# A change to a kernel

A Trainium2 kernel in raw Bass. Each change is traced through the code before it is run; then its result is given, and at the end why.

## The inputs

From the reference program:

~~~python
kernel_name = 'mk_prb_d2_jaxref_r8_b1c2cc'
~~~

The reference program's inputs, by name, type and shape:

~~~text
L0_attn_x: float32 [8, 256, 256]
L0_attn_W: float32 [256, 256]
L0_attn_lam_logit: float32 [4]
L0_attn_eta: float32 [4]
L0_attn_gamma: float32 [256]
L0_attn_beta: float32 [256]
L0_ffn_Wg: float32 [8, 256, 256]
L0_ffn_Wu: float32 [8, 256, 256]
L0_ffn_Wd: float32 [8, 256, 256]
L0_ffn_Ga: float32 [2, 256, 64]
L0_ffn_Gb: float32 [2, 64, 256]
L0_ffn_Ua: float32 [2, 256, 64]
L0_ffn_Ub: float32 [2, 64, 256]
L0_ffn_Da: float32 [2, 256, 64]
L0_ffn_Db: float32 [2, 64, 256]
L0_ffn_Wr: float32 [256, 8]
L0_ffn_temperature: float32 [1]
L1_attn_Wr: float32 [256, 256]
L1_attn_Wk: float32 [256, 256]
L1_attn_Wv: float32 [256, 256]
L1_attn_Wo: float32 [256, 256]
L1_attn_decay: float32 [256]
L1_attn_gn_weight: float32 [256]
L1_attn_gn_bias: float32 [256]
L1_ffn_gate_w: float32 [8, 256]
L1_ffn_expert_w: float32 [8, 256, 256]
L1_ffn_expert_b: float32 [8, 256]
~~~

## The kernel

This version passes the check below. Parts that the changes do not touch are left out, as marked.

~~~python
import math
from contextlib import ExitStack
import numpy as np
import concourse.bass as bass
from concourse import mybir
from concourse.alu_op_type import AluOpType as ALU
F32 = mybir.dt.float32
F32R = mybir.dt.float32r
I32 = mybir.dt.int32
U32 = mybir.dt.uint32
ACT = mybir.ActivationFunctionType
AX = mybir.AxisListType
P = 128
BATCH, TIME, D = 8, 256, 256
E = 8
RANK = 64
LORA = 6
KC = D // P
GB = 2
GT = GB * TIME
TILES = GT // P
GROUPS = BATCH // GB
SCAN_STEP = 5
SCANS = 4
PAIRS = E // 2
JOBS = PAIRS * TILES
BIAS_ROWS = (0, 32, 64)
BIAS_K = 96
LN_EPS = 1e-5
GN_EPS = 1e-5
CENTER = 1.0 / math.e
LOWER = 0.5 - math.log(4.0 / 3.0)
LOWER_LOGIT = math.log(LOWER / (1.0 - LOWER))
ORDER = (2, 3, 4, 0, 1, 5, 6, 7)
NAMES = [f"gate{ORDER[0]}", f"up{ORDER[0]}"]
for _s in range(1, E):
    NAMES += [f"gate{ORDER[_s]}", f"up{ORDER[_s]}", f"down{ORDER[_s - 1]}"]
# ... lines 38 to 40 left out
WHERE = {name: n for n, name in enumerate(NAMES)}
MATS = len(NAMES)
WHOLE = slice(0, TILES)
HALVES = (slice(0, TILES // 2), slice(TILES // 2, TILES))
FIRST = 2
LORA_NAMES = ("gate0", "up0", "gate1", "up1", "down0", "down1")
CHUNKS = ((0, 1), (1, 2), (2, 4), (4, 5), (5, 8), (8, 10), (10, 13), (13, 17), (17, 21), (21, 25), (25, 28),
          (28, 32), (32, 36), (36, 37))
CHUNK_OF = {n: c for c, (first, end) in enumerate(CHUNKS) for n in range(first, end)}
assert sorted(CHUNK_OF) == list(range(MATS))
HIGH_BY = (7, 10, 13, 19, 24, 28, 32, MATS)
WARMUPS = 24
SMALL = 2 * KC * E + 2 * SCANS + 1 + 3 * KC
class Chain:
    def __init__(self, eng, sem):
        self.eng, self.sem, self.count = eng, sem, 0
    def __call__(self, instruction):
        self.count += 1
        instruction.then_inc(self.sem, 1)
        self.eng.wait_ge(self.sem, self.count)
def build(nc, x, weights, lora_gu, lora_down, small, bias, gamma_row, beta_row, out):
    ctx = ExitStack()
    with ctx:
        def sb(name, shape, dt=F32):
            return ctx.enter_context(nc.sbuf_tensor(name, shape, dt))
        def sem(name):
            return ctx.enter_context(nc.semaphore(name))
        w_hi = sb("w_hi", [P, MATS, KC, D], F32R)
# ... lines 69 to 75 left out
        beta = sb("beta", [P, D])
# ... lines 77 to 80 left out
        temp = small_in[:, 2 * KC * E + 2 * SCANS:2 * KC * E + 2 * SCANS + 1]
# ... lines 82 to 111 left out
        stats0 = sb("stats0", [P, TILES, 6])
        mv0 = sb("mv0", [P, TILES, 2])
        rstd0 = sb("rstd0", [P, TILES])
        stats_h = sb("stats_h", [P, TILES, 6])
        mv_h = sb("mv_h", [P, TILES, 2])
        rstd_h = sb("rstd_h", [P, TILES])
        shift_h = sb("shift_h", [P, TILES])
# ... lines 119 to 125 left out
        rstd_g = sb("rstd_g", [P, GB])
        gain_g = sb("gain_g", [P, KC, GB])
        shift_g = sb("shift_g", [P, KC, GB])
        newton = sb("newton", [P, 3, TILES])
        logit0 = sb("logit0", [P, TILES, E])
        th0 = sb("th0", [P, TILES, E])
        dist = sb("dist", [P, TILES, E])
# ... lines 133 to 149 left out
        G0, U0, G1, U1, D0, D1, M0, M1 = [
            ctx.enter_context(nc.psum_tensor(n, [P, 512], F32))
            for n in ("G0", "U0", "G1", "U1", "D0", "D1", "M0", "M1")]
        GU = [G0, U0, G1, U1]
        DN = [D0, D1]
        MT = [M0, M1]
        LORA_PS = [D0, D1, M0, M1, M0, M1]
        LORA_FACTORS = [(gu_factors, 0), (gu_factors, 0), (gu_factors, RANK), (gu_factors, RANK),
                        (down_factors, 0), (down_factors, 0)]
        chunk_loaded = [sem(f"chunk_loaded{n}") for n in range(len(CHUNKS))]
        lora_gu_loaded = [sem(f"lora_gu_loaded{e}") for e in range(2)]
        lora_down_loaded = sem("lora_down_loaded")
        small_loaded = sem("small_loaded")
        warm_made = sem("warm_made")
        first_normed = sem("first_normed")
        shift_first = sem("shift_first")
        beta_loaded = sem("beta_loaded")
        gamma_loaded = sem("gamma_loaded")
        bias_loaded = sem("bias_loaded")
# ... lines 169 to 177 left out
        lora_ps = sem("lora_ps")
        lora_added = sem("lora_added")
        high_ready = sem("high_ready")
        first_ready = sem("first_ready")
        rest_ready = sem("rest_ready")
        chain_setup = sem("chain_setup")
        chain_front = sem("chain_front")
        chain_scan = sem("chain_scan")
        logit0_ps = sem("logit0_ps")
        logit0_ready = sem("logit0_ready")
        chain_back = sem("chain_back")
        xn_ready = sem("xn_ready")
# ... lines 190 to 197 left out
        scan_stats_ready = sem("scan_stats_ready")
# ... lines 199 to 205 left out
        mid_ready = sem("mid_ready")
        mid_hi_ready = sem("mid_hi_ready")
        mid_lo_ready = sem("mid_lo_ready")
        down_ps = sem("down_ps")
        down_added = sem("down_added")
        yn_ready = sem("yn_ready")
# ... lines 212 to 218 left out
        gates_ready = sem("gates_ready")
# ... lines 220 to 234 left out
        def at(g, per, n):
            return g * per + n
        def w_at(tile, name, k, cols=slice(0, D)):
            return tile[:, WHERE[name], k, cols]
        def load_x(eng, g, half):
            rows = x[bass.ds(g * GT + half * 2 * P, 2 * P), :]
            eng.dma_start(xres[:, 2 * half:2 * half + 2, :], rows.rearrange("(t p) d -> p t d", p=P))\
                .then_inc(x_loaded[half], 16)
        def halves_of(bank):
            return bank[:, :].rearrange("p (n d) -> p n d", n=2)
        block = ctx.enter_context(nc.Block())
        @block.sync
        def _(sp):
            def load_chunk(c):
                first, end = CHUNKS[c]
                sp.dma_start(w_raw[:, first:end, :], weights[:, first:end, :]).then_inc(chunk_loaded[c], 16)
            def load_gu(e):
                rows = slice(e * RANK, (e + 1) * RANK)
                sp.dma_start(gu_factors[rows, :, :], lora_gu[rows, :, :]).then_inc(lora_gu_loaded[e], 16)
            sp.sem_inc(stored, 16 * TILES)
            sp.sem_inc(result_ready, TILES)
            load_x(sp, 0, 0)
            for c in range(3):
                load_chunk(c)
            load_gu(0)
            for c in range(3, 5):
                load_chunk(c)
            sp.dma_start(beta[:, :], beta_row[:, :].partition_broadcast(P)).then_inc(beta_loaded, 16)
            load_chunk(5)
            load_gu(1)
            load_chunk(6)
            sp.dma_start(down_factors[:, :, :], lora_down[:, :, :]).then_inc(lora_down_loaded, 16)
            sp.wait_ge(bias_made, 1)
            for row in BIAS_ROWS:
                sp.dma_start(bias_raw[row:row + E, :], bias[:, :]).then_inc(bias_loaded, 16)
            for c in range(7, len(CHUNKS)):
                load_chunk(c)
            sp.wait_ge(toep_made, 1)
            sp.dma_start(gamma[:, :], gamma_row[:, :].partition_broadcast(P)).then_inc(gamma_loaded, 16)
            def group(g):
                for t in range(TILES):
                    sp.wait_ge(result_ready, at(g, TILES, t + 1) + TILES)
                    sp.dma_start(out[bass.ds(g * GT + t * P, P), :], ln[:, t, :]).then_inc(stored, 16)
            for g in range(GROUPS):
                group(g)
            sp.wait_ge(stored, 16 * TILES * (GROUPS + 1))
        @block.gpsimd
        def _(pool):
# ... lines 283 to 286 left out
            nc.gpsimd.memset(bias_raw[:, :], 0.0).then_inc(bias_made, 1)
            pool.wait_ge(const_made, 3)
            nc.gpsimd.affine_select(out=ident[:, :], in_=ident[:, :], compare_op=ALU.not_equal, fill=1.0,
                                    base=0, pattern=[[-1, P]], channel_multiplier=1).then_inc(const_made, 1)
            nc.gpsimd.affine_select(out=carry_gain[:, 0, :], in_=carry_gain[:, 0, :],
                                    compare_op=ALU.not_equal, fill=1.0, base=0, pattern=[[-1, TIME]],
                                    channel_multiplier=1).then_inc(const_made, 1)
            def add_beta(g):
                pool.wait_ge(xn_ready, at(g, TILES, TILES))
                if g == 0:
                    pool.wait_ge(first_normed, 2)
                for t in range(TILES):
                    last = nc.gpsimd.tensor_tensor(xres[:, t, :], xres[:, t, :], beta[:, :], ALU.add)
                last.then_inc(beta_added, 1)
            def split_low(first, end):
                for n in range(first, end):
                    pool.wait_ge(high_ready, n + 1)
                    flat = w_lo[:, n, :, :].rearrange("p k d -> p (k d)")
                    nc.gpsimd.tensor_tensor(flat, w_raw[:, n, :],
                                            w_hi[:, n, :, :].rearrange("p k d -> p (k d)").bitcast(F32),
                                            ALU.subtract).then_inc(rest_ready, 1)
            pool.wait_ge(xn_ready, TILES)
            split_low(2, 4)
            pool.wait_ge(toep_made, 1)
            split_low(4, 5)
            pool.wait_ge(beta_loaded, 16)
            add_beta(0)
            split_low(5, 6)
            pool.wait_ge(mid_ready, at(0, 2 * E, 2 * 1 + 2))
            split_low(6, 8)
            pool.wait_ge(routed, 1)
            split_low(8, 10)
            pool.wait_ge(mid_ready, at(0, 2 * E, 2 * 2 + 1))
            split_low(10, 12)
            def split_behind(e, first, middle, end):
                pool.wait_ge(mid_ready, at(0, 2 * E, 2 * e + 1))
                split_low(first, middle)
                pool.wait_ge(mid_lo_ready, at(0, 2 * E, 2 * e + 2))
                split_low(middle, end)
            split_behind(3, 12, 13, 17)
            split_behind(4, 17, 19, 20)
            split_behind(5, 20, 22, 26)
            pool.wait_ge(bias_loaded, 16 * 3)
            nc.gpsimd.tensor_copy(bias_w[:, :], bias_raw[0:BIAS_K, :]).then_inc(bias_made, 1)
            pool.wait_ge(bias_made, 2)
            row = BIAS_ROWS[1]
            nc.gpsimd.tensor_tensor(bias_w[row:row + E, :], bias_raw[row:row + E, :],
                                    bias_w[row:row + E, :].bitcast(F32), ALU.subtract).then_inc(bias_made, 1)
            pool.wait_ge(bias_made, 3)
            nc.gpsimd.memset(mean_w, 1.0 / P).then_inc(bias_made, 1)
            pool.wait_ge(mid_ready, at(0, 2 * E, 2 * 6 + 1))
            split_low(26, 29)
            pool.wait_ge(scan_stats_ready, 1)
            split_low(29, 30)
            def scan_add(g):
                pool.wait_ge(gamma_loaded, 16)
                for t in range(TILES):
                    pool.wait_ge(scan_normed, at(g, TILES, t + 1))
                    nc.gpsimd.tensor_tensor(scan_part[:, t, :], scan_part[:, t, :], gamma[:, :], ALU.mult)\
                        .then_inc(scan_scaled, 1)
                pool.wait_ge(down_added, at(g, 2 * E, 2 * SCAN_STEP + 2))
                for t in range(TILES):
                    pool.wait_ge(scan_scaled, at(g, TILES, t + 1))
                    nc.gpsimd.tensor_tensor(acc[:, t, :], acc[:, t, :], scan_part[:, t, :], ALU.add)\
                        .then_inc(scan_added, 1)
            def att_low(g):
                for c in range(KC):
                    pool.wait_ge(att_hi_ready, at(g, KC, c + 1))
                    nc.gpsimd.tensor_tensor(att_lo[:, c, :], ln[:, 2 * c:2 * c + 2, :].rearrange("p b t -> p (b t)"),
                                            att_hi[:, c, :].bitcast(F32), ALU.subtract).then_inc(att_lo_ready, 1)
            for g in range(GROUPS):
                if 0 < g < GROUPS - 1:
                    add_beta(g + 1)
                scan_add(g)
                if g == 0:
                    pool.wait_ge(gates_ready, 1)
                    split_low(30, 32)
                    pool.wait_ge(gain_ready, 1)
                    split_low(32, 36)
                    add_beta(1)
                    split_low(36, MATS)
                att_low(g)
        @block.tensor
        def _(pe):
            def need(name):
                n = WHERE[name] + 1
                if n <= FIRST:
                    pe.wait_ge(first_ready, n)
                else:
                    pe.wait_ge(rest_ready, n - FIRST)
            def passes(out_ap, pairs, first=True, last=True):
                n = 0
                for a_hi, a_lo, b_hi, b_lo in pairs:
                    for a, b in ((a_hi, b_hi), (a_hi, b_lo), (a_lo, b_hi)):
                        ins = nc.tensor.matmul(out_ap, a, b, start=(first and n == 0),
                                               stop=(last and n == 3 * len(pairs) - 1))
                        n += 1
                return ins
            def lora(i):
                src, row = LORA_FACTORS[i]
                a, b = src[row:row + RANK, 2 * (i % 2), :], src[row:row + RANK, 2 * (i % 2) + 1, :]
                for k in range(KC):
                    ins = nc.tensor.matmul(LORA_PS[i][:, k * D:(k + 1) * D], a[:, k * P:(k + 1) * P], b,
                                           start=True, stop=True)
                ins.then_inc(lora_ps, 1)
            def transpose_x(g):
                for k in range(KC):
                    for t in range(TILES):
                        if k == 0:
                            pe.wait_ge(xn_ready, at(g, TILES, t + 1))
                            if g == 0 and t >= 2:
                                pe.wait_ge(first_normed, t - 1)
                        ins = nc.tensor.transpose(MT[k][:, t * P:(t + 1) * P], ln[:, t, k * P:(k + 1) * P],
                                                  ident[:, :])
                    ins.then_inc(xT_ps, 1)
            def router(bank, layer, hi, lo, done):
                for t in range(TILES):
                    cols = slice(t * P, (t + 1) * P)
                    for n, (part, k) in enumerate([(part, k) for part in (hi, lo) for k in range(KC)]):
                        ins = nc.tensor.matmul(bank[:, t * 2 * E:(t + 1) * 2 * E], part[:, k, cols],
                                               routers[:, layer, k, :, :].rearrange("p a e -> p (a e)"),
                                               start=n == 0, stop=n == 2 * KC - 1)
                ins.then_inc(done, 1)
# ... lines 410 to 418 left out
            def scan(g):
                pe.wait_ge(z_lo_ready, at(g, GB, GB))
                now = (toep_hi[:, 0:P], toep_lo[:, 0:P])
                before = (toep_hi[:, P:TIME], toep_lo[:, P:TIME])
                passes(M0[:, :], [(*now, yT_hi[:, 0, :], yT_lo[:, 0, :])]).then_inc(h_ps, 1)
                passes(M1[:, :], [(*before, yT_hi[:, 0, :], yT_lo[:, 0, :]),
                                  (*now, yT_hi[:, 1, :], yT_lo[:, 1, :])]).then_inc(h_ps, 1)
            def first_gate_up():
                for up in range(2):
# ... lines 428 to 431 left out
                        pe.wait_ge(xT_hi_ready, k + 1)
                        nc.tensor.matmul(GU[up][:, :], w_hi[:, n, k, cols], xT_hi[:, k, :], start=k == 0, stop=False)
                    for k in range(KC):
                        pe.wait_ge(first_ready, n + 1)
                        nc.tensor.matmul(GU[up][:, :], w_lo[:, n, k, cols], xT_hi[:, k, :], start=False, stop=False)
                    for k in range(KC):
                        pe.wait_ge(xT_lo_ready, k + 1)
# ... lines 439 to 441 left out
            def gate_up(g, e, chunks=range(KC)):
                for q in [2 * c + up for c in chunks for up in range(2)]:
                    c, up = q // 2, q % 2
                    if e:
                        pe.wait_ge(mid_ready if up else silu_ready, at(g, 2 * E, 2 * (e - 1) + c + 1))
                    name = f"{'up' if up else 'gate'}{ORDER[e]}"
                    if c == 0:
                        need(name)
                    passes(GU[q][:, :], [(w_at(w_hi, name, k, slice(c * P, (c + 1) * P)),
                                          w_at(w_lo, name, k, slice(c * P, (c + 1) * P)),
                                          xT_hi[:, k, :], xT_lo[:, k, :]) for k in range(KC)])\
                        .then_inc(gu_ps, 1)
# ... lines 454 to 473 left out
            def logits(g, parts=1):
                pe.wait_ge(yT_lo_ready, at(g, KC, KC * parts))
                router(M1, 1, yT_hi, yT_lo, logit1_ps)
# ... lines 477 to 509 left out
            def transpose_gates(g):
                pe.wait_ge(gates_ready, at(g, 1, 1))
                for t in range(TILES):
                    ins = nc.tensor.transpose(D0[0:BIAS_K, t * P:(t + 1) * P], gates_wide[:, t, :], ident[:, :])
                ins.then_inc(gatesT_ps, 1)
# ... lines 515 to 533 left out
            gate_up(0, 0, [1])
            pe.wait_ge(routers_ready, 1)
            router(M0, 0, xT_hi, xT_lo, logit0_ps)
            pe.wait_ge(lora_gu_loaded[0], 16)
            for i in (0, 1):
                lora(i)
            def group(g, nxt):
                for e in range(1, E):
                    gate_up(g, e)
                    if e == SCAN_STEP + 1:
                        scan(g)
                    if g == 0 and e == 1:
                        pe.wait_ge(lora_gu_loaded[1], 16)
                        pe.wait_ge(logit0_ready, 1)
                        for i in (2, 3):
                            lora(i)
                        pe.wait_ge(lora_added, 2)
                    if g == 0 and e == 2:
                        pe.wait_ge(lora_down_loaded, 16)
                        pe.wait_ge(lora_added, 4)
                        for i in (4, 5):
                            lora(i)
                    if e == 1:
                        pe.wait_ge(logit0_ready, at(g, 1, 1))
                        pe.wait_ge(result_ready, at(g, TILES, 0) + TILES)
                    down(g, e - 1)
# ... lines 560 to 608 left out
        def _(act):
            def copy(o, i):
                return nc.scalar.activation(o, i, ACT.Copy)
            act.dma_start(small_in[:, :], small[:, :]).then_inc(small_loaded, 16)
            load_x(act, 0, 1)
            def high(n):
                if NAMES[n] in LORA_NAMES:
                    act.wait_ge(lora_added, LORA_NAMES.index(NAMES[n]) + 1)
                else:
                    act.wait_ge(chunk_loaded[CHUNK_OF[n]], 16)
                copy(w_hi[:, n, :, :].rearrange("p k d -> p (k d)"), w_raw[:, n, :]).then_inc(high_ready, 1)
            def x_high(g):
                for k in range(KC):
                    act.wait_ge(xT_ps, at(g, KC, k + 1))
                    copy(xT_hi[:, k, :], MT[k][:, :]).then_inc(xT_hi_ready, 1)
            def z_high(g):
                for b in range(GB):
                    act.wait_ge(z_ps, at(g, GB, b + 1))
                    copy(z_hi[:, :, b, :], halves_of(MT[b])).then_inc(z_hi_ready, 1)
            def silu(g, e, c, mid_used=True):
                act.wait_ge(gu_ps, at(g, 4 * E, 4 * e + 2 * c + 1))
                if mid_used:
                    act.wait_ge(mid_lo_ready, at(g, 2 * E, 2 * (e - 1) + c + 1 if e else 0))
                nc.scalar.activation(mid[:, c, :], GU[2 * c][:, :], ACT.Silu).then_inc(silu_ready, 1)
            def mid_high(g, e, c):
                act.wait_ge(mid_ready, at(g, 2 * E, 2 * e + c + 1))
                copy(mid_hi[:, e % 2, c, :], mid[:, c, :]).then_inc(mid_hi_ready, 1)
            def route_start(g):
                act.wait_ge(logit0_ready, at(g, 1, 1))
                nc.scalar.activation(th0[:, :, :], logit0[:, :, :], ACT.Tanh, scale=0.5).then_inc(route_act, 1)
# ... lines 639 to 644 left out
            def scan_norm(g):
                act.wait_ge(scan_stats_ready, at(g, 1, 1))
                for t in range(TILES):
                    nc.scalar.activation(scan_part[:, t, :], MT[t % 2][:, (t // 2) * D:(t // 2 + 1) * D],
                                         ACT.Identity, scale=rstd_h[:, t:t + 1], bias=shift_h[:, t:t + 1])\
                        .then_inc(scan_normed, 1)
            def first_norm():
                act.wait_ge(shift_first, 1)
                for t in (2, 3):
                    nc.scalar.activation(ln[:, t, :], xres[:, t, :], ACT.Identity, scale=rstd0[:, t:t + 1],
                                         bias=shift_h[:, t:t + 1]).then_inc(first_normed, 1)
            act.wait_ge(small_loaded, 16)
            nc.scalar.activation(lam[:, 0, :], lam[:, 0, :], ACT.Tanh, scale=0.5).then_inc(lam_tanh, 1)
            nc.scalar.activation(decay, decay, ACT.Tanh, scale=0.5).then_inc(decay_tanh, 1)
            high(0)
            high(1)
            first_norm()
            high(2)
            x_high(0)
            high(3)
# ... lines 665 to 679 left out
            def group(g, nxt, split_weights=False):
                for e in range(2 if split_weights else 1, E):
                    if e == SCAN_STEP + 2:
                        scan_norm(g)
                    silu(g, e, 0)
                    silu(g, e, 1)
                    for c in range(KC):
                        mid_high(g, e, c)
                    if split_weights:
                        for n in range(HIGH_BY[e - 1], HIGH_BY[e]):
                            high(n)
                    if e == 2 and nxt is not None:
                        act.wait_ge(down_added, at(g, 2 * E, 2))
                        for half in range(2):
                            load_x(act, nxt, half)
                    if e == SCAN_STEP:
                        z_high(g)
                if nxt is not None:
                    x_high(nxt)
                    silu(nxt, 0, 0)
                for part, tiles in enumerate([WHOLE] if nxt is not None else HALVES):
                    cols = slice(tiles.start * P, tiles.stop * P)
                    for k in range(KC):
                        act.wait_ge(yT_ps, at(g, KC, KC * part + k + 1))
                        copy(yT_hi[:, k, cols], MT[k][:, cols]).then_inc(yT_hi_ready, 1)
                if nxt is not None:
                    mid_high(nxt, 0, 0)
                    route_start(nxt)
                    silu(nxt, 0, 1)
                    mid_high(nxt, 0, 1)
                def tanh_r(c, mid_used, parts=1):
                    act.wait_ge(rkv_ps, at(g, 6, 3 * c + 1 + 6 * (parts - 1)))
                    act.wait_ge(mid_lo_ready, mid_used)
                    nc.scalar.activation(mid[:, c, :], GU[2 * c][:, :], ACT.Tanh, scale=0.5)\
                        .then_inc(r_ready, 1)
                def tanh_gap():
                    act.wait_ge(gap_ready, at(g, 1, 1))
                    nc.scalar.activation(th1[:, :], gap[:, :], ACT.Tanh, scale=0.5).then_inc(th1_ready, 1)
                if nxt is not None:
                    tanh_r(0, at(nxt, 2 * E, 1))
                    tanh_gap()
                    route_exp(nxt)
                    tanh_r(1, at(nxt, 2 * E, 2))
                else:
                    for c in range(KC):
                        tanh_r(c, at(g, 2 * E, 2 * E), parts=2)
                    tanh_gap()
                act.wait_ge(gatesT_ps, at(g, 1, 1))
                copy(gatesT[:, :], D0[0:BIAS_K, :]).then_inc(gatesT_ready, 1)
                act.wait_ge(gain_ready, at(g, 1, 1))
                for c in range(KC):
                    for b in range(GB):
                        nc.scalar.activation(att[:, c, b, :], att[:, c, b, :], ACT.Identity,
                                             scale=gain_g[:, c, b:b + 1], bias=shift_g[:, c, b:b + 1])\
                            .then_inc(normed, 1)
                for c in range(KC):
                    act.wait_ge(normed, at(g, 4, GB * (c + 1)))
                    copy(att_hi[:, c, :], ln[:, 2 * c:2 * c + 2, :].rearrange("p b t -> p (b t)"))\
                        .then_inc(att_hi_ready, 1)
# ... lines 739 to 741 left out
        def _(dve):
# ... lines 743 to 747 left out
            def carry_wait():
                v.memset(carrier[:, :], 0.0)
            def rsqrt(link, y, var, eps, n):
                w, t, q = [newton[:, i, 0:n] for i in range(3)]
                link(v.tensor_scalar(w, var, eps, None, ALU.add))
                link(v.tensor_scalar(y.bitcast(I32), w.bitcast(I32), -0.5, float(0x5F3759DF), ALU.mult, ALU.add))
                link(v.tensor_tensor(t, y, w, ALU.mult))
                link(v.tensor_tensor(t, t, y, ALU.mult))
                link(v.scalar_tensor_tensor(q, t, -10.0 / 3.0, t, ALU.add, ALU.mult))
                link(v.scalar_tensor_tensor(y, q, 5.0, y, ALU.add, ALU.mult))
                link(v.tensor_tensor(t, y, w, ALU.mult))
                link(v.scalar_tensor_tensor(q, t, -0.5 * 0.375 ** 3, y, ALU.mult, ALU.mult))
                link(v.scalar_tensor_tensor(y, q, 1.5 * 0.375, y, ALU.add, ALU.mult))
            def norm_stats(link, tiles, stats, mv, rstd):
                for t in range(TILES):
                    ins = v.bn_stats(stats[:, t, :], tiles[t])
                norm_end(link, ins, stats, mv, rstd)
            def norm_end(link, last_stats, stats, mv, rstd, tiles=WHOLE):
                link(last_stats)
                carry_wait()
                for t in range(tiles.start, tiles.stop):
                    ins = v.bn_aggr(mv[:, t, :], stats[:, t, :])
                link(ins)
                rsqrt(link, rstd[:, tiles], mv[:, tiles, 1], LN_EPS, tiles.stop - tiles.start)
            def low(o, i, hi):
                return v.tensor_tensor(o, i, hi.bitcast(F32), ALU.subtract)
            def x_stats(g):
                for t in range(TILES):
                    if t % 2 == 0:
                        dve.wait_ge(x_loaded[t // 2], at(g, 16, 16))
                    ins = v.bn_stats(stats0[:, t, :], xres[:, t, :])
                return ins
            def x_norm(g, last_stats):
                norm_end(front, last_stats, stats0, mv0, rstd0)
                if g == 0:
                    v.scalar_tensor_tensor(shift_h[:, :], mv0[:, :, 0], -1.0, rstd0[:, :], ALU.mult, ALU.mult)\
                        .then_inc(shift_first, 1)
                for t in range(2 if g == 0 else TILES):
                    v.tensor_scalar(ln[:, t, :], xres[:, t, :], mv0[:, t, 0:1], rstd0[:, t:t + 1],
                                    ALU.subtract, ALU.mult).then_inc(xn_ready, TILES - 1 if g == 0 and t else 1)
            def x_low(g):
                for k in range(KC):
                    dve.wait_ge(xT_hi_ready, at(g, KC, k + 1))
                    low(xT_lo[:, k, :], MT[k][:, :], xT_hi[:, k, :]).then_inc(xT_lo_ready, 1)
            def z_low(g):
                for b in range(GB):
                    dve.wait_ge(z_hi_ready, at(g, GB, b + 1))
                    low(z_lo[:, :, b, :], halves_of(MT[b]), z_hi[:, :, b, :]).then_inc(z_lo_ready, 1)
# ... lines 796 to 814 left out
            def per_tile(a):
                return a.unsqueeze(2).broadcast_to([P, TILES, E])
            def route_start(g, bank=D0):
                dve.wait_ge(logit0_ps, at(g, 1, 1))
                front(v.tensor_scalar(halves[:, :, :, :].rearrange("p t a e -> p (t a e)"),
                                      bank[:, 0:TILES * 2 * E], inv_temp[:, 0:1], None, ALU.mult))
                v.tensor_tensor(logit0[:, :, :], halves[:, :, 0, :], halves[:, :, 1, :], ALU.add)\
                    .then_inc(logit0_ready, 1)
                dve.wait_ge(logit0_ready, at(g, 1, 1))
                front(v.tensor_scalar(zone[:, :, :], logit0[:, :, :], LOWER_LOGIT, None, ALU.is_ge))
                front(v.scalar_tensor_tensor(zone[:, :, :], logit0[:, :, :], 0.0, zone[:, :, :],
                                             ALU.is_le, ALU.mult))
            def route_middle(g):
                dve.wait_ge(route_act, at(g, 3, 1))
                front(v.tensor_scalar(dist[:, :, :], th0[:, :, :], 0.5, 0.5 - CENTER, ALU.mult, ALU.add))
                v.scalar_tensor_tensor(dist[:, :, :], dist[:, :, :], -1.0, dist[:, :, :], ALU.mult, ALU.max)\
                    .then_inc(route_dve, 1)
# ... lines 832 to 847 left out
                def norm(row):
                    front(v.tensor_reduce(sums[:, :], row, AX.X, ALU.add))
                    front(v.tensor_scalar(sums[:, :], sums[:, :], 1e-8, None, ALU.max))
                    front(v.reciprocal(sums[:, :], sums[:, :]))
# ... lines 852 to 864 left out
            def mid_mul(g, e, chunks=range(KC)):
                for c in chunks:
                    dve.wait_ge(silu_ready, at(g, 2 * E, 2 * e + c + 1))
                    dve.wait_ge(gu_ps, at(g, 4 * E, 4 * e + 2 * c + 2))
                    v.tensor_tensor(mid[:, c, :], mid[:, c, :], GU[2 * c + 1][:, :], ALU.mult)\
                        .then_inc(mid_ready, 1)
            def mid_low(g, e, chunks=range(KC)):
                for c in chunks:
                    dve.wait_ge(mid_hi_ready, at(g, 2 * E, 2 * e + c + 1))
                    low(mid_lo[:, e % 2, c, :], mid[:, c, :], mid_hi[:, e % 2, c, :]).then_inc(mid_lo_ready, 1)
# ... lines 875 to 982 left out
            def make_scan_matrix(scans):
                if 0 in scans:
                    dve.wait_ge(lam_tanh, 1)
                    dve.wait_ge(const_made, 5)
                    setup(v.tensor_scalar(lam[:, 0, :], lam[:, 0, :], 0.5, 0.5, ALU.mult, ALU.add))
                unit, run = carry_gain[:, 0, :], carry_gain[:, 1, :]
                for k in scans:
                    setup(v.tensor_tensor_scan(run, lam[:, 0, k:k + 1].broadcast_to([P, TIME]), unit, 0.0,
                                               ALU.mult, ALU.add))
                    setup(v.scalar_tensor_tensor(gamma[:, :], run, lam[:, 1, k:k + 1],
                                                 gamma[:, :] if k else unit, ALU.mult, ALU.add))
                if SCANS - 1 in scans:
                    setup(v.tensor_copy(toep_hi[:, :], gamma[:, :]))
                    low(toep_lo[:, :], gamma[:, :], toep_hi[:, :]).then_inc(toep_made, 1)
            def make_carry_gain(c):
                if c == 0:
                    dve.wait_ge(toep_made, 1)
                    dve.wait_ge(decay_tanh, 1)
                    setup(v.tensor_scalar(decay, decay, 0.5, 0.5, ALU.mult, ALU.add))
                    setup(v.tensor_scalar(decay, decay, 1e-7, None, ALU.max))
                p = carry_gain[:, c, :]
                d = decay[:, c:c + 1].broadcast_to([P, TIME - 1])
                setup(v.memset(p[:, 0:1], 1.0))
                setup(v.tensor_tensor_scan(p[:, 1:TIME], d, d, 1.0, ALU.mult, ALU.min))
                setup(v.tensor_scalar(p, p, 1e10, 1.0, ALU.mult, ALU.min))
            def split_routers():
                dve.wait_ge(small_loaded, 16)
                setup(v.reciprocal(inv_temp[:, :], temp))
                hi, lo = [routers[:, :, :, part, :].rearrange("p n k e -> p (n k) e") for part in range(2)]
                setup(v.tensor_copy(hi, router_raw))
                low(lo, router_raw, hi).then_inc(routers_ready, 1)
            def add_lora(i):
                n = WHERE[LORA_NAMES[i]]
                dve.wait_ge(chunk_loaded[CHUNK_OF[n]], 16)
                dve.wait_ge(lora_ps, i + 1)
                v.tensor_tensor(w_raw[:, n, :], w_raw[:, n, :], LORA_PS[i][:, :], ALU.add).then_inc(lora_added, 1)
            def first_low(n):
                dve.wait_ge(high_ready, n + 1)
                low(w_lo[:, n, :, :].rearrange("p k d -> p (k d)"), w_raw[:, n, :],
                    w_hi[:, n, :, :].rearrange("p k d -> p (k d)")).then_inc(first_ready, 1)
            v.memset(xT_lo[:, 0, :].bitcast(F32), 0.0).then_inc(warm_made, 1)
            split_routers()
            x_norm(0, x_stats(0))
            first_low(0)
            first_low(1)
            x_low(0)
            make_scan_matrix(range(SCANS))
            make_carry_gain(0)
            mid_mul(0, 0)
            mid_low(0, 0)
            add_lora(0)
            add_lora(1)
            route_start(0, M0)
            mid_mul(0, 1, [0])
            route_middle(0)
            route_best(0)
            mid_mul(0, 1, [1])
            def group(g, nxt, first=False):
                for e in range(1, E):
                    if not (first and e == 1):
                        mid_mul(g, e, [0])
                        if first and e == 2:
                            add_lora(2)
                            add_lora(3)
                        if first and e == 3:
                            add_lora(4)
                            add_lora(5)
                        if e == SCAN_STEP - 1 and nxt is not None:
                            dve.wait_ge(stored, at(g, 16 * TILES, 16 * TILES))
                            stats = x_stats(nxt)
# ... lines 1053 to 1062 left out
                        x_norm(nxt, stats)
                    if e == SCAN_STEP:
                        z_low(g)
                    if first and e == SCAN_STEP + 1:
                        make_carry_gain(1)
                if nxt is not None:
                    x_low(nxt)
                if nxt is None:
# ... lines 1071 to 1110 left out
def kernel(L0_attn_x, L0_attn_W, L0_attn_lam_logit, L0_attn_eta, L0_attn_gamma, L0_attn_beta, L0_ffn_Wg,
# ... lines 1112 to 1124 left out
    def factors(pairs):
        return np.stack([m for first, second in pairs for m in (a(first).T, a(second))], axis=1)
# ... lines 1127 to 1148 left out
    args = [nc.dram_tensor(k, v.shape, mybir.dt.from_np(v.dtype), kind="ExternalInput").ap()
            for k, v in arrays.items()]
    out = nc.dram_tensor("out", (BATCH * TIME, D), F32, kind="ExternalOutput").ap()
# ... lines 1152 to 1155 left out
~~~

## The check

Each version is built for the chip and then run in the instruction-level simulator with its race detector on. The run must end, and the outputs must be finite and agree with the reference within bounds. A version can fail by a data race, a semaphore race, a deadlock, NaN or inf, wrong values, a read of memory that it has not written, or a refusal by the build. The simulator fills memory that was never written with NaN and refuses most reads of bytes that still belong to an earlier tile. The race detector takes semaphore waits and drains, with what follows from them, as order. Queue order serves between TensorE's matmuls and transposes, except in the row-tile case below; on another engine it does not order a compute instruction's write after an earlier compute instruction's read, whatever the distance. It also counts as data races, when nothing orders them, two engines on one PSUM bank and 32-partition quadrant, reads included; two matmuls from different row tiles of one tiling mode into one bank and quadrant; and two Pool instructions in which different Q7 cores both read or both write the same 16 partitions, the cores being counted from each operand's start partition. A wait on an engine's compute instruction covers its earlier compute instructions. Most reads of SBUF or PSUM bytes last written under another tensor's name are refused, padding included.

## Change 1, to the kernel above

~~~diff
--- before.py
+++ after.py
@@ -31,7 +31,7 @@
 CENTER = 1.0 / math.e
 LOWER = 0.5 - math.log(4.0 / 3.0)
 LOWER_LOGIT = math.log(LOWER / (1.0 - LOWER))
-ORDER = (2, 3, 4, 0, 1, 5, 6, 7)
+ORDER = (2, 3, 4, 5, 6, 7, 0, 1)
 NAMES = [f"gate{ORDER[0]}", f"up{ORDER[0]}"]
 for _s in range(1, E):
     NAMES += [f"gate{ORDER[_s]}", f"up{ORDER[_s]}", f"down{ORDER[_s - 1]}"]
@@ -42,14 +42,15 @@
 MATS = len(NAMES)
 WHOLE = slice(0, TILES)
 HALVES = (slice(0, TILES // 2), slice(TILES // 2, TILES))
-FIRST = 2
 LORA_NAMES = ("gate0", "up0", "gate1", "up1", "down0", "down1")
 CHUNKS = ((0, 1), (1, 2), (2, 4), (4, 5), (5, 8), (8, 10), (10, 13), (13, 17), (17, 21), (21, 25), (25, 28),
           (28, 32), (32, 36), (36, 37))
 CHUNK_OF = {n: c for c, (first, end) in enumerate(CHUNKS) for n in range(first, end)}
 assert sorted(CHUNK_OF) == list(range(MATS))
-HIGH_BY = (7, 10, 13, 19, 24, 28, 32, MATS)
-WARMUPS = 24
+HIGH_BY = (7, 10, 14, 19, 23, 30, 34, MATS)
+VECTOR_LOW = (0, 1, 28, 29, 32, 33)
+POOL_LOW = tuple(n for n in range(MATS) if n not in VECTOR_LOW)
+WARMUPS = 20
 SMALL = 2 * KC * E + 2 * SCANS + 1 + 3 * KC
 class Chain:
     def __init__(self, eng, sem):
@@ -112,6 +113,7 @@
         stats0 = sb("stats0", [P, TILES, 6])
         mv0 = sb("mv0", [P, TILES, 2])
         rstd0 = sb("rstd0", [P, TILES])
+        shift0 = sb("shift0", [P, TILES])
         stats_h = sb("stats_h", [P, TILES, 6])
         mv_h = sb("mv_h", [P, TILES, 2])
         rstd_h = sb("rstd_h", [P, TILES])
@@ -126,7 +128,7 @@
         rstd_g = sb("rstd_g", [P, GB])
         gain_g = sb("gain_g", [P, KC, GB])
         shift_g = sb("shift_g", [P, KC, GB])
-        newton = sb("newton", [P, 3, TILES])
+        newton = sb("newton", [P, 2, TILES])
         logit0 = sb("logit0", [P, TILES, E])
         th0 = sb("th0", [P, TILES, E])
         dist = sb("dist", [P, TILES, E])
@@ -153,7 +155,7 @@
         GU = [G0, U0, G1, U1]
         DN = [D0, D1]
         MT = [M0, M1]
-        LORA_PS = [D0, D1, M0, M1, M0, M1]
+        LORA_PS = [M0, M1, M0, M1, M0, M1]
         LORA_FACTORS = [(gu_factors, 0), (gu_factors, 0), (gu_factors, RANK), (gu_factors, RANK),
                         (down_factors, 0), (down_factors, 0)]
         chunk_loaded = [sem(f"chunk_loaded{n}") for n in range(len(CHUNKS))]
@@ -161,8 +163,9 @@
         lora_down_loaded = sem("lora_down_loaded")
         small_loaded = sem("small_loaded")
         warm_made = sem("warm_made")
-        first_normed = sem("first_normed")
-        shift_first = sem("shift_first")
+        table_loaded = sem("table_loaded")
+        x_shift_ready = sem("x_shift_ready")
+        xn_act_ready = sem("xn_act_ready")
         beta_loaded = sem("beta_loaded")
         gamma_loaded = sem("gamma_loaded")
         bias_loaded = sem("bias_loaded")
@@ -178,8 +181,8 @@
         lora_ps = sem("lora_ps")
         lora_added = sem("lora_added")
         high_ready = sem("high_ready")
-        first_ready = sem("first_ready")
-        rest_ready = sem("rest_ready")
+        vector_low_ready = sem("vector_low_ready")
+        pool_low_ready = sem("pool_low_ready")
         chain_setup = sem("chain_setup")
         chain_front = sem("chain_front")
         chain_scan = sem("chain_scan")
@@ -254,15 +257,12 @@
             sp.sem_inc(stored, 16 * TILES)
             sp.sem_inc(result_ready, TILES)
             load_x(sp, 0, 0)
-            for c in range(3):
+            for c in range(5):
                 load_chunk(c)
             load_gu(0)
-            for c in range(3, 5):
+            for c in range(5, 7):
                 load_chunk(c)
-            sp.dma_start(beta[:, :], beta_row[:, :].partition_broadcast(P)).then_inc(beta_loaded, 16)
-            load_chunk(5)
             load_gu(1)
-            load_chunk(6)
             sp.dma_start(down_factors[:, :, :], lora_down[:, :, :]).then_inc(lora_down_loaded, 16)
             sp.wait_ge(bias_made, 1)
             for row in BIAS_ROWS:
@@ -292,9 +292,8 @@
                                     compare_op=ALU.not_equal, fill=1.0, base=0, pattern=[[-1, TIME]],
                                     channel_multiplier=1).then_inc(const_made, 1)
             def add_beta(g):
-                pool.wait_ge(xn_ready, at(g, TILES, TILES))
-                if g == 0:
-                    pool.wait_ge(first_normed, 2)
+                pool.wait_ge(xn_ready, at(g, 2, 2))
+                pool.wait_ge(xn_act_ready, at(g, 2, 2))
                 for t in range(TILES):
                     last = nc.gpsimd.tensor_tensor(xres[:, t, :], xres[:, t, :], beta[:, :], ALU.add)
                 last.then_inc(beta_added, 1)
@@ -304,28 +303,20 @@
                     flat = w_lo[:, n, :, :].rearrange("p k d -> p (k d)")
                     nc.gpsimd.tensor_tensor(flat, w_raw[:, n, :],
                                             w_hi[:, n, :, :].rearrange("p k d -> p (k d)").bitcast(F32),
-                                            ALU.subtract).then_inc(rest_ready, 1)
-            pool.wait_ge(xn_ready, TILES)
+                                            ALU.subtract).then_inc(pool_low_ready, 1)
+            pool.wait_ge(beta_loaded, 16)
+            add_beta(0)
             split_low(2, 4)
             pool.wait_ge(toep_made, 1)
-            split_low(4, 5)
-            pool.wait_ge(beta_loaded, 16)
-            add_beta(0)
-            split_low(5, 6)
+            split_low(4, 7)
             pool.wait_ge(mid_ready, at(0, 2 * E, 2 * 1 + 2))
-            split_low(6, 8)
+            split_low(7, 8)
             pool.wait_ge(routed, 1)
-            split_low(8, 10)
-            pool.wait_ge(mid_ready, at(0, 2 * E, 2 * 2 + 1))
-            split_low(10, 12)
-            def split_behind(e, first, middle, end):
-                pool.wait_ge(mid_ready, at(0, 2 * E, 2 * e + 1))
-                split_low(first, middle)
-                pool.wait_ge(mid_lo_ready, at(0, 2 * E, 2 * e + 2))
-                split_low(middle, end)
-            split_behind(3, 12, 13, 17)
-            split_behind(4, 17, 19, 20)
-            split_behind(5, 20, 22, 26)
+            split_low(8, 14)
+            pool.wait_ge(mid_ready, at(0, 2 * E, 2 * 4 + 1))
+            split_low(14, 17)
+            pool.wait_ge(xn_ready, at(1, 2, 2))
+            split_low(17, 28)
             pool.wait_ge(bias_loaded, 16 * 3)
             nc.gpsimd.tensor_copy(bias_w[:, :], bias_raw[0:BIAS_K, :]).then_inc(bias_made, 1)
             pool.wait_ge(bias_made, 2)
@@ -334,10 +325,6 @@
                                     bias_w[row:row + E, :].bitcast(F32), ALU.subtract).then_inc(bias_made, 1)
             pool.wait_ge(bias_made, 3)
             nc.gpsimd.memset(mean_w, 1.0 / P).then_inc(bias_made, 1)
-            pool.wait_ge(mid_ready, at(0, 2 * E, 2 * 6 + 1))
-            split_low(26, 29)
-            pool.wait_ge(scan_stats_ready, 1)
-            split_low(29, 30)
             def scan_add(g):
                 pool.wait_ge(gamma_loaded, 16)
                 for t in range(TILES):
@@ -359,21 +346,21 @@
                     add_beta(g + 1)
                 scan_add(g)
                 if g == 0:
-                    pool.wait_ge(gates_ready, 1)
+                    pool.wait_ge(yn_ready, TILES)
                     split_low(30, 32)
                     pool.wait_ge(gain_ready, 1)
-                    split_low(32, 36)
+                    split_low(34, 36)
                     add_beta(1)
                     split_low(36, MATS)
                 att_low(g)
         @block.tensor
         def _(pe):
             def need(name):
-                n = WHERE[name] + 1
-                if n <= FIRST:
-                    pe.wait_ge(first_ready, n)
+                n = WHERE[name]
+                if n in VECTOR_LOW:
+                    pe.wait_ge(vector_low_ready, VECTOR_LOW.index(n) + 1)
                 else:
-                    pe.wait_ge(rest_ready, n - FIRST)
+                    pe.wait_ge(pool_low_ready, POOL_LOW.index(n) + 1)
             def passes(out_ap, pairs, first=True, last=True):
                 n = 0
                 for a_hi, a_lo, b_hi, b_lo in pairs:
@@ -393,9 +380,10 @@
                 for k in range(KC):
                     for t in range(TILES):
                         if k == 0:
-                            pe.wait_ge(xn_ready, at(g, TILES, t + 1))
-                            if g == 0 and t >= 2:
-                                pe.wait_ge(first_normed, t - 1)
+                            if t < 2:
+                                pe.wait_ge(xn_ready, at(g, 2, t + 1))
+                            else:
+                                pe.wait_ge(xn_act_ready, at(g, 2, t - 1))
                         ins = nc.tensor.transpose(MT[k][:, t * P:(t + 1) * P], ln[:, t, k * P:(k + 1) * P],
                                                   ident[:, :])
                     ins.then_inc(xT_ps, 1)
@@ -432,7 +420,7 @@
                         pe.wait_ge(xT_hi_ready, k + 1)
                         nc.tensor.matmul(GU[up][:, :], w_hi[:, n, k, cols], xT_hi[:, k, :], start=k == 0, stop=False)
                     for k in range(KC):
-                        pe.wait_ge(first_ready, n + 1)
+                        pe.wait_ge(vector_low_ready, n + 1)
                         nc.tensor.matmul(GU[up][:, :], w_lo[:, n, k, cols], xT_hi[:, k, :], start=False, stop=False)
                     for k in range(KC):
                         pe.wait_ge(xT_lo_ready, k + 1)
@@ -534,23 +522,24 @@
             gate_up(0, 0, [1])
             pe.wait_ge(routers_ready, 1)
             router(M0, 0, xT_hi, xT_lo, logit0_ps)
-            pe.wait_ge(lora_gu_loaded[0], 16)
-            for i in (0, 1):
-                lora(i)
             def group(g, nxt):
                 for e in range(1, E):
                     gate_up(g, e)
                     if e == SCAN_STEP + 1:
                         scan(g)
-                    if g == 0 and e == 1:
+                    if g == 0 and e == 2:
+                        pe.wait_ge(logit0_ready, 1)
+                        pe.wait_ge(lora_gu_loaded[0], 16)
+                        for i in (0, 1):
+                            lora(i)
+                    if g == 0 and e == 3:
+                        pe.wait_ge(lora_added, 2)
                         pe.wait_ge(lora_gu_loaded[1], 16)
-                        pe.wait_ge(logit0_ready, 1)
                         for i in (2, 3):
                             lora(i)
-                        pe.wait_ge(lora_added, 2)
-                    if g == 0 and e == 2:
+                    if g == 0 and e == 4:
+                        pe.wait_ge(lora_added, 4)
                         pe.wait_ge(lora_down_loaded, 16)
-                        pe.wait_ge(lora_added, 4)
                         for i in (4, 5):
                             lora(i)
                     if e == 1:
@@ -611,6 +600,7 @@
                 return nc.scalar.activation(o, i, ACT.Copy)
             act.dma_start(small_in[:, :], small[:, :]).then_inc(small_loaded, 16)
             load_x(act, 0, 1)
+            act.dma_start(beta[:, :], beta_row[:, :].partition_broadcast(P)).then_inc(beta_loaded, 16)
             def high(n):
                 if NAMES[n] in LORA_NAMES:
                     act.wait_ge(lora_added, LORA_NAMES.index(NAMES[n]) + 1)
@@ -648,17 +638,18 @@
                     nc.scalar.activation(scan_part[:, t, :], MT[t % 2][:, (t // 2) * D:(t // 2 + 1) * D],
                                          ACT.Identity, scale=rstd_h[:, t:t + 1], bias=shift_h[:, t:t + 1])\
                         .then_inc(scan_normed, 1)
-            def first_norm():
-                act.wait_ge(shift_first, 1)
+            def x_norm(g):
+                act.wait_ge(x_shift_ready, at(g, 1, 1))
                 for t in (2, 3):
                     nc.scalar.activation(ln[:, t, :], xres[:, t, :], ACT.Identity, scale=rstd0[:, t:t + 1],
-                                         bias=shift_h[:, t:t + 1]).then_inc(first_normed, 1)
+                                         bias=shift0[:, t:t + 1]).then_inc(xn_act_ready, 1)
             act.wait_ge(small_loaded, 16)
+            nc.scalar.activation(shift0[:, 0:1], temp, ACT.Silu).then_inc(table_loaded, 1)
             nc.scalar.activation(lam[:, 0, :], lam[:, 0, :], ACT.Tanh, scale=0.5).then_inc(lam_tanh, 1)
             nc.scalar.activation(decay, decay, ACT.Tanh, scale=0.5).then_inc(decay_tanh, 1)
             high(0)
             high(1)
-            first_norm()
+            x_norm(0)
             high(2)
             x_high(0)
             high(3)
@@ -685,6 +676,10 @@
                     silu(g, e, 1)
                     for c in range(KC):
                         mid_high(g, e, c)
+                    if e == SCAN_STEP and nxt is not None:
+                        x_norm(nxt)
+                    if e == SCAN_STEP:
+                        z_high(g)
                     if split_weights:
                         for n in range(HIGH_BY[e - 1], HIGH_BY[e]):
                             high(n)
@@ -692,8 +687,6 @@
                         act.wait_ge(down_added, at(g, 2 * E, 2))
                         for half in range(2):
                             load_x(act, nxt, half)
-                    if e == SCAN_STEP:
-                        z_high(g)
                 if nxt is not None:
                     x_high(nxt)
                     silu(nxt, 0, 0)
@@ -748,16 +741,11 @@
             def carry_wait():
                 v.memset(carrier[:, :], 0.0)
             def rsqrt(link, y, var, eps, n):
-                w, t, q = [newton[:, i, 0:n] for i in range(3)]
-                link(v.tensor_scalar(w, var, eps, None, ALU.add))
-                link(v.tensor_scalar(y.bitcast(I32), w.bitcast(I32), -0.5, float(0x5F3759DF), ALU.mult, ALU.add))
-                link(v.tensor_tensor(t, y, w, ALU.mult))
-                link(v.tensor_tensor(t, t, y, ALU.mult))
-                link(v.scalar_tensor_tensor(q, t, -10.0 / 3.0, t, ALU.add, ALU.mult))
-                link(v.scalar_tensor_tensor(y, q, 5.0, y, ALU.add, ALU.mult))
-                link(v.tensor_tensor(t, y, w, ALU.mult))
-                link(v.scalar_tensor_tensor(q, t, -0.5 * 0.375 ** 3, y, ALU.mult, ALU.mult))
-                link(v.scalar_tensor_tensor(y, q, 1.5 * 0.375, y, ALU.add, ALU.mult))
+                t, q = [newton[:, i, 0:n] for i in range(2)]
+                link(v.tensor_scalar(y, var, eps, -0.5, ALU.add, ALU.mult))
+                link(v.scalar_tensor_tensor(t, var, eps, y, ALU.add, ALU.mult))
+                link(v.scalar_tensor_tensor(q, t, -0.5, y, ALU.mult, ALU.mult))
+                link(v.scalar_tensor_tensor(y, q, 1.5, y, ALU.add, ALU.mult))
             def norm_stats(link, tiles, stats, mv, rstd):
                 for t in range(TILES):
                     ins = v.bn_stats(stats[:, t, :], tiles[t])
@@ -780,11 +768,12 @@
             def x_norm(g, last_stats):
                 norm_end(front, last_stats, stats0, mv0, rstd0)
                 if g == 0:
-                    v.scalar_tensor_tensor(shift_h[:, :], mv0[:, :, 0], -1.0, rstd0[:, :], ALU.mult, ALU.mult)\
-                        .then_inc(shift_first, 1)
-                for t in range(2 if g == 0 else TILES):
+                    dve.wait_ge(table_loaded, 1)
+                v.scalar_tensor_tensor(shift0[:, :], mv0[:, :, 0], -1.0, rstd0[:, :], ALU.mult, ALU.mult)\
+                    .then_inc(x_shift_ready, 1)
+                for t in range(2):
                     v.tensor_scalar(ln[:, t, :], xres[:, t, :], mv0[:, t, 0:1], rstd0[:, t:t + 1],
-                                    ALU.subtract, ALU.mult).then_inc(xn_ready, TILES - 1 if g == 0 and t else 1)
+                                    ALU.subtract, ALU.mult).then_inc(xn_ready, 1)
             def x_low(g):
                 for k in range(KC):
                     dve.wait_ge(xT_hi_ready, at(g, KC, k + 1))
@@ -1016,22 +1005,19 @@
                 dve.wait_ge(chunk_loaded[CHUNK_OF[n]], 16)
                 dve.wait_ge(lora_ps, i + 1)
                 v.tensor_tensor(w_raw[:, n, :], w_raw[:, n, :], LORA_PS[i][:, :], ALU.add).then_inc(lora_added, 1)
-            def first_low(n):
+            def vector_low(n):
                 dve.wait_ge(high_ready, n + 1)
                 low(w_lo[:, n, :, :].rearrange("p k d -> p (k d)"), w_raw[:, n, :],
-                    w_hi[:, n, :, :].rearrange("p k d -> p (k d)")).then_inc(first_ready, 1)
+                    w_hi[:, n, :, :].rearrange("p k d -> p (k d)")).then_inc(vector_low_ready, 1)
             v.memset(xT_lo[:, 0, :].bitcast(F32), 0.0).then_inc(warm_made, 1)
             split_routers()
             x_norm(0, x_stats(0))
-            first_low(0)
-            first_low(1)
+            vector_low(0)
             x_low(0)
+            vector_low(1)
             make_scan_matrix(range(SCANS))
-            make_carry_gain(0)
             mid_mul(0, 0)
             mid_low(0, 0)
-            add_lora(0)
-            add_lora(1)
             route_start(0, M0)
             mid_mul(0, 1, [0])
             route_middle(0)
@@ -1041,12 +1027,12 @@
                 for e in range(1, E):
                     if not (first and e == 1):
                         mid_mul(g, e, [0])
-                        if first and e == 2:
-                            add_lora(2)
-                            add_lora(3)
-                        if first and e == 3:
-                            add_lora(4)
-                            add_lora(5)
+                        if first and e in (3, 4, 5):
+                            add_lora(2 * e - 6)
+                            add_lora(2 * e - 5)
+                        if first and e in (6, 7):
+                            vector_low(VECTOR_LOW[2 * e - 10])
+                            vector_low(VECTOR_LOW[2 * e - 9])
                         if e == SCAN_STEP - 1 and nxt is not None:
                             dve.wait_ge(stored, at(g, 16 * TILES, 16 * TILES))
                             stats = x_stats(nxt)
@@ -1063,8 +1049,8 @@
                         x_norm(nxt, stats)
                     if e == SCAN_STEP:
                         z_low(g)
-                    if first and e == SCAN_STEP + 1:
-                        make_carry_gain(1)
+                    if first and e in (3, 5):
+                        make_carry_gain((e - 3) // 2)
                 if nxt is not None:
                     x_low(nxt)
                 if nxt is None:
~~~

### Trace

**1. Diff, hunk by hunk.**
- ORDER moves experts 0 and 1 to the end; NAMES and WHERE shift.
- FIRST goes; HIGH_BY, VECTOR_LOW, POOL_LOW and WARMUPS change.
- New `shift0` [P, 4]; `newton` shrinks from 3 to 2 rows.
- LORA_PS uses banks M0/M1 only.
- Semaphores `table_loaded`, `x_shift_ready`, `xn_act_ready`, `vector_low_ready`, `pool_low_ready` replace four others.
- SP loads are reordered; `beta` is loaded from the ACT queue.
- Pool: `add_beta` waits and the `split_low` schedule.
- PE: `need`, `transpose_x` waits, LoRA moved to e = 2, 3, 4.
- ACT: a Silu into `shift0`, `x_norm` for every group, `z_high` earlier.
- DVE: `rsqrt` rewritten, `x_norm` does two tiles, `vector_low`, LoRA adds at e = 3, 4, 5, carry gain at e = 3, 5.

**2. Low-part counts.** POOL_LOW has 37 - 6 = 31 entries. Pool issues ranges 2-4, 4-7, 7-8, 8-14, 14-17, 17-28, 30-32, 34-36, 36-37, which gives 2+2... counted out: 2+3+1+6+3+11+2+2+1 = 31, in POOL_LOW order. DVE issues 0, 1, then at e = 6 `VECTOR_LOW[2 * e - 10]` = index 2 and 3 (28, 29), and at e = 7 index 4 and 5 (32, 33). `need` waits for index + 1 on each, so the counts match.

**3. Do the high parts deadlock with LoRA?** ACT runs `range(HIGH_BY[e - 1], HIGH_BY[e])`: e = 2 takes 10..13, e = 3 14..18, e = 4 19..22, e = 5 23..29, e = 6 30..33, e = 7 34..36. DVE adds LoRA 0, 1 at e = 3, 2, 3 at e = 4, 4, 5 at e = 5, each after `mid_mul(g, e, [0])`, which needs ACT's silu of that e. By the printed loop alone gate0/up0 are 17, 18, gate1/up1 are 20, 21, and down0 is 22. Then `high(22)` at e = 4 would wait `lora_added` 5, which DVE reaches only at e = 5: a cycle. But lines 38 to 40 directly follow the loop's first body line, and may extend NAMES inside or after the loop. One extra name inserted before index 22 puts down0 at 23, in the e = 5 batch. Every batch then meets its add. The printed lines do not settle where down0 stands, so this remains a possible hang, not a proven one.

**4. 28 and 29 on DVE at e = 6.** `dve.wait_ge(high_ready, n + 1)` wants 30; ACT reaches 30 at the end of e = 5. For 33 it wants 34; ACT reaches 34 at the end of e = 6. Neither batch waits on the DVE's later work: closed.

**5. LoRA in M0/M1.** `router(M0, ...)` is read by DVE `route_start(0, M0)`; PE waits `logit0_ready` 1 at e = 2 before `lora(0)`. That increment comes after the linked read of the bank. `lora(2)` waits `lora_added` 2 and `lora(4)` waits 4, so DVE's reads precede each overwrite. After `lora(4)` and `lora(5)`, DVE reads the banks at e = 5; the next writer (scan input or `transpose_x`) has its waits partly left out. Pool starts `split_low(17, 28)` only after `xn_ready` 4, so any weight of that range is behind those adds if `x_norm(1)` stands behind them, but the placement of that call is left out.

**6. `shift0`: who writes and reads?** ACT's Silu writes column 0 from `temp` after `small_loaded` 16. DVE waits `table_loaded` 1 before its first write of all columns, so the two writes are ordered. ACT reads it after `x_shift_ready` g + 1, whose increment sits on that DVE write. The scale `rstd0` was written earlier on DVE through `front` links. For the next group, DVE rewrites `shift0` after `x_low`, which waits `xT_hi_ready`; ACT issues that copy behind its own `x_norm`, and PE transposed on `xn_act_ready`. Closed.

**7. `ln` and `xres` for tiles 2 and 3.** ACT now writes `ln[:, 2:4, :]` for later groups. DVE waited `stored` before `x_stats(nxt)`, and `x_shift_ready` follows, so the store's read is ordered before ACT's write. `add_beta` rewrites `xres` after both `xn_ready` 2(g+1) and `xn_act_ready` 2(g+1), so the ACT and DVE reads are finished. PE takes t < 2 from `xn_ready` t + 1 and t = 2, 3 from `xn_act_ready` t - 1 = 1, 2. Closed.

**8. `beta` and the SP loads.** `beta` is loaded on ACT's queue with its own semaphore, and Pool waits `beta_loaded` 16 before `add_beta(0)`. The Trainium skill's DMA page says a DMA's data has landed only at the full 16, which is what is awaited. Chunks 0..6 are all issued, then 7 onward. Closed.

**9. Carry gain.** `make_carry_gain(0)` runs at e = 3 and rewrites `carry_gain[:, 0, :]`, the `unit` of the scan matrix. It waits `toep_made` 1, after the linked uses. At e = 5, c = 1 uses `decay` made at e = 3. Closed by the `setup` links.

**10. `rsqrt` arithmetic.** `t, q = [newton[:, i, 0:n] for i in range(2)]` fits the two rows, and every instruction is linked, so there is no stale read. What do the values become? Let w = var + eps.
- `v.tensor_scalar(y, var, eps, -0.5, ALU.add, ALU.mult)` gives y0 = (var + eps) · (-0.5) = -0.5w.
- `scalar_tensor_tensor(t, var, eps, y, ALU.add, ALU.mult)` gives t = w · y0 = -0.5w².
- `scalar_tensor_tensor(q, t, -0.5, y, ALU.mult, ALU.mult)` gives q = -0.5 · w · y0² = -0.125w³.
- `scalar_tensor_tensor(y, q, 1.5, y, ALU.add, ALU.mult)` gives y = (1.5 - 0.125w³) · (-0.5w).

The last three lines are one Newton step y0(1.5 - 0.5·w·y0²), which improves a y0 already near w^-0.5. The first line supplies -0.5w: a product, where the removed code built its seed from the bit pattern with `0x5F3759DF`. For w = 1 the result is 1.375 · (-0.5) = -0.6875 against 1. For w = 0.01 it is about -0.0075 against 10.

**11. Could the error cancel?** `rstd0` scales `ln` directly in `v.tensor_scalar(ln..., ALU.subtract, ALU.mult)`, and `shift0 = -mean · rstd0` stays consistent with it. The normalised x is thus the right one times -0.69 when w is near 1, with the sign reversed. It then feeds a router and `ACT.Silu`, which are not odd, so the sign cannot drop out. `norm_end` uses the same function for other norms. The error is a polynomial in the variance, hence finite for moderate inputs; no division or root in it makes a NaN.

**12. Weighing.** The printed lines order the riskiest new access, ACT's read of `shift0`, through `x_shift_ready`. The possible hang in step 3 depends on left-out lines, and the batch sizes suit an inserted name. The wrong `rstd` in step 10 is certain on every schedule and reaches the output. The forecast is a run that ends with finite values far from the reference; a hang is the second possibility, overflow to inf a distant third.

Verdict before the run: it gives wrong values (chance of passing: 3 in 100).

### Result

The version produced NaN or inf.

~~~text
NonfiniteError: newton has 130 nonfinite elements, 25.390625%
~~~

## Trying a fix

Step 10 found the fault: the product -0.5w as seed makes `rstd` a polynomial in w. The 130 nonfinite elements of `newton`, 25.390625% of 512 (P by TILES), likely are its powers overflowing on inputs an earlier wrong norm enlarged. The repair tried here supplies a true reciprocal-root seed.

~~~diff
--- before.py
+++ after.py
@@ -742,9 +742,14 @@
                 v.memset(carrier[:, :], 0.0)
             def rsqrt(link, y, var, eps, n):
-                t, q = [newton[:, i, 0:n] for i in range(2)]
-                link(v.tensor_scalar(y, var, eps, -0.5, ALU.add, ALU.mult))
-                link(v.scalar_tensor_tensor(t, var, eps, y, ALU.add, ALU.mult))
-                link(v.scalar_tensor_tensor(q, t, -0.5, y, ALU.mult, ALU.mult))
-                link(v.scalar_tensor_tensor(y, q, 1.5, y, ALU.add, ALU.mult))
+                w, t = [newton[:, i, 0:n] for i in range(2)]
+                link(v.tensor_scalar(w, var, eps, None, ALU.add))
+                link(v.tensor_scalar(y.bitcast(I32), w.bitcast(I32), -0.5, float(0x5F3759DF), ALU.mult, ALU.add))
+                link(v.tensor_tensor(t, y, w, ALU.mult))
+                link(v.tensor_tensor(t, t, y, ALU.mult))
+                link(v.scalar_tensor_tensor(t, t, -10.0 / 3.0, t, ALU.add, ALU.mult))
+                link(v.scalar_tensor_tensor(y, t, 5.0, y, ALU.add, ALU.mult))
+                link(v.tensor_tensor(t, y, w, ALU.mult))
+                link(v.scalar_tensor_tensor(t, t, -0.5 * 0.375 ** 3, y, ALU.mult, ALU.mult))
+                link(v.scalar_tensor_tensor(y, t, 1.5 * 0.375, y, ALU.add, ALU.mult))
             def norm_stats(link, tiles, stats, mv, rstd):
                 for t in range(TILES):
~~~

The seed again comes from the bit pattern, and both refinements repeat the arithmetic of the version that passed, so `rstd` is finite and right. Updating `t` in place keeps `newton` at two rows, and `link` orders every step. No count outside the chain changes. The remaining risk is a hang or race that the nonfinite values hid, such as the weight order of step 3, which rests on left-out lines. Chance of passing: 86 in 100.

The patched version passed the check.

The run confirms that a sound seed ends the nonfinite values and that the outputs agree; no chip run was made. It does not show which norm overflowed first. The patch cures the fault and adds no order beyond the chain's own links. It gives up the shortened `rsqrt`, nine linked instructions again in place of four, but keeps the two rows of `newton`. The printed code shows no second place to mend.

## Why change 1 failed

The rule comes from the arithmetic: a Newton step for w^-0.5 needs a seed already near the root. Before the change the bit-pattern seed gave one. At large w the wrong y grows as w⁴/16 and leaves fp32 near w = 8.6e9, before q does near 1.4e13. A chip would be harmed too (not run): by the Trainium skill's VectorE page its compute is fp32, so the same wrong scale arises.

The trace in hindsight. Step 10 was right about the line and its formulas. Step 11 stopped short at "hence finite for moderate inputs; no division or root in it makes a NaN". That holds as written, but the forecast of finite values in step 12 took every norm's input to stay moderate, though step 11 says `norm_end` serves other norms. For large w, a norm's output variance goes roughly as w⁹/256 instead of staying near 1, and that compounding was never followed. So step 12 ranked overflow "a distant third". The inputs are not printed, so overflow could be seen as a real risk rather than proved.

Step 3's possible hang is not real: the patched version keeps the same `ORDER`, `HIGH_BY` and LoRA schedule, and its run ends. Step 2's count opens with a stray "2+2", but its final sum of 31 is right.

To carry over. When a rewrite of an iterative inverse root changes the seed, check that the seed approximates the root, and then follow a wrong result through the later norms that reuse the function: a w⁴ growth can turn wrong values into overflow.
